# A change to a kernel

A Trainium2 kernel in raw Bass. Each change is traced through the code before it is run; then its result is given, and at the end why.

## The inputs

From the reference program:

~~~python
kernel_name = 'mk_gnn_ffn_d1_gnn_r64_a5ac6f'
~~~

The reference program's inputs, by name, type and shape:

~~~text
x: float32 [10000, 512]
src: int32 [2500]
dst: int32 [2500]
edge_attr_128: float32 [2500, 128]
L0_gnn_W1: float32 [512, 640]
L0_gnn_b1: float32 [512]
L0_gnn_W2: float32 [512, 512]
L0_gnn_b2: float32 [512]
L0_gnn_W_ih: float32 [1536, 512]
L0_gnn_W_hh: float32 [1536, 512]
L0_gnn_b_ih: float32 [1536]
L0_gnn_b_hh: float32 [1536]
L0_gnn_gamma: float32 [512]
L0_gnn_beta: float32 [512]
L0_gnn_run_mean: float32 [512]
L0_gnn_run_var: float32 [512]
L0_ffn_Wg: float32 [512, 8]
L0_ffn_bg: float32 [8]
L0_ffn_W1: float32 [8, 512, 32]
L0_ffn_b1: float32 [8, 32]
L0_ffn_W2: float32 [8, 32, 512]
L0_ffn_b2: float32 [8, 512]
L0_ffn_Ws1: float32 [512, 32]
L0_ffn_bs1: float32 [32]
L0_ffn_Ws2: float32 [32, 512]
L0_ffn_bs2: float32 [512]
~~~

## The kernel

This version passes the check below. Parts that the changes do not touch are left out, as marked.

~~~python
import concourse.bass as bass
from concourse import mybir
F32 = mybir.dt.float32
F32R = mybir.dt.float32r
I32 = mybir.dt.int32
U32 = mybir.dt.uint32
ALU = mybir.AluOpType
ACT = mybir.ActivationFunctionType
# ... lines 9 to 16 stand in the diff
    E = R * EC
# ... lines 18 to 26 stand in the diff
    V = HS + NE + 1
    SUP = 4
    NSUP = EC // SUP
# ... lines 30 to 36 stand in the diff
    assert SUP % GS == 0
    cursor = [(nc.sbuf_base + 63) // 64 * 64]
    def place(name, shape, dt=F32):
        size = 4
        for n in shape[1:]:
            size *= n
        at = cursor[0]
        cursor[0] = (at + size + 31) // 32 * 32
        return nc.alloc_sbuf_tensor_at(name, list(shape), dt, offset=at)
# ... lines 46 to 50 left out
        at = cursor[0] - (size + 31) // 32 * 32
# ... lines 52 to 63 left out
    f1_lo, f1_raw = place_low("f1_lo", [P, DK, F1])
    region_f2 = cursor[0]
    f2_hi = place("f2_hi", [P, KF, D], F32R)
    f2_lo, f2_raw = place_low("f2_lo", [P, KF - 1, D])
    region_a = cursor[0]
    whh_hi = place("whh_hi", [P, DK, G3], F32R)
    whh_lo, whh_raw = place_low("whh_lo", [P, DK, G3])
    region_b = cursor[0]
    bank = [nc.alloc_psum_tensor(f"bank{k}", [P, 512], F32) for k in range(8)]
    def sem(name):
        return nc.alloc_semaphore(name)
    def wait_from(eng, s, n):
        if not isinstance(n, int) or n > 0:
            eng.wait_ge(s, n)
    held = {e: sem(f"held_{e}") for e in ("pool", "dve")}
    cursor[0] = region_f
    same = place("same", [R, SUP, SW], F32R)
    paired = place("paired", [R, GE, 8, 8])
    group_paired = place("group_paired", [R, NSUP, SUP, SUP])
    assert cursor[0] <= region_f2
    cursor[0] = region_f2
    msg_hi = place("msg_hi", [R, SUP, D], F32R)
    assert cursor[0] <= region_a
    cursor[0] = region_a
# ... lines 88 to 91 left out
    xs = place("xs", [R, SUP, D])
    row_i = place("row_i", [R, SW], I32)
    b2_row = place("b2_row", [R, D])
    assert cursor[0] <= region_b
# ... lines 96 to 101 stand in the diff
    a_lo = place("a_lo", [P, DK, SW], F32R)
    region_g = cursor[0]
    g_out = place("g_out", [R, GS, G3])
    region_bias = cursor[0]
    ig_bias = place("ig_bias", [R, G3])
    src_i = place("src_i", [R, EC], I32)
# ... lines 108 to 113 stand in the diff
    node_init = place("node_init", [R, NT], I32)
# ... lines 115 to 117 left out
    nm_e = place("nm_e", [R, SUP])
# ... lines 119 to 139 stand in the diff
    region_e = cursor[0]
    m_hi = place("m_hi", [P, K1, SW], F32R)
    m_lo, m_raw = place_low("m_lo", [P, K1, SW])
    r_hi = place("r_hi", [P, DK, SW], F32R)
# ... lines 144 to 151 stand in the diff
    b2_in = sem("b2_in")
    dst_in = sem("dst_in")
    consts = sem("consts")
    iotas = sem("iotas")
# ... lines 156 to 163 left out
    f1_in = sem("f1_in")
    f2_in = sem("f2_in")
    f2_set = sem("f2_set")
# ... lines 167 to 172 left out
    whh_hi_done = sem("whh_hi_done")
    whh_lo_done = sem("whh_lo_done")
# ... lines 175 to 179 left out
    row_in = sem("row_in")
    dst_f_done = sem("dst_f_done")
    table_init = sem("table_init")
    xs_in = [sem(f"xs_in{j}") for j in range(SUP)]
# ... lines 184 to 189 left out
    t_e = sem("t_e")
# ... lines 191 to 202 left out
    same_done = sem("same_done")
    agg = sem("agg")
    a_hi_done = sem("a_hi_done")
# ... lines 206 to 213 stand in the diff
    all_dst_in = sem("all_dst_in")
# ... lines 215 to 221 stand in the diff
    table_in = sem("table_in")
    w1v = w1t.rearrange("(k p) n -> p k n", p=P)
# ... lines 224 to 242 stand in the diff
    assert FIRST % UNROLL == 0
    cursor[0] = region_e
    slot_at = place("slot_at", [R, 2], I32)
# ... lines 246 to 254 left out
    neg_mean = {k: place(f"neg_mean{k}", [R, 1]) for k in (1, 2)}
# ... lines 256 to 261 stand in the diff
    hn_raw = place("hn_raw", [R, 2, D])
# ... lines 263 to 279 left out
    hid = place("hid", [R, 2, KF * P])
    extra = place("extra", [R, V])
# ... lines 282 to 294 left out
    hid_set = sem("hid_set")
# ... lines 296 to 357 left out
        def first(self, k):
            return isinstance(self.i, int) and self.t + k == 0
# ... lines 360 to 397 left out
    def turn(pe, to, rows_of, chunks):
        for k in range(chunks):
            last = pe.transpose(to[:, k * R:(k + 1) * R], rows_of[:, k * P:(k + 1) * P], ident[0:R, 0:R])
        return last
    def turn_h(pe, p):
# ... lines 403 to 422 stand in the diff
            def attributes(g):
                wait_from(sp, l1, DK * g)
                sp.dma_start(m_raw[:, K1 - 1, :], attr_t[:, g * SW:(g + 1) * SW]).then_inc(attr_in, 16)
            def destinations(g):
                sp.wait_ge(same_done, SUP * g)
# ... lines 428 to 434 stand in the diff
            sp.dma_start(w1_raw[:, 3:K1, :], w1v[:, 3:K1, :]).then_inc(w1_in[1], 16)
            sp.wait_ge(xs_in[SUP - 1], 16)
# ... lines 437 to 444 stand in the diff
                sp.dma_start(bn_cols[:, n, :], of.rearrange("(p k) -> p k", p=P)).then_inc(bn_in, 16)
            for k in range(DK):
# ... lines 447 to 452 stand in the diff
            sp.dma_start(slot_of_node[0:N, :].rearrange("(p t) o -> p (t o)", t=NT), node_init[:, :])\
                .then_inc(table_init, 16)
            destinations(1)
            sp.wait_ge(bn_step, 5)
            sp.dma_start(bn_rows.rearrange("n (p k) -> p n k", p=P), bn_cols[:, 0:2, :]).then_inc(bn_out, 16)
# ... lines 458 to 465 stand in the diff
            for g in range(1, NSUP - 1):
# ... lines 467 to 473 left out
            sp.wait_ge(l2, EC)
            sp.wait_ge(msg_done, EC)
            for t in range(2):
                sp.dma_start(xt[:, t, :], x_tiles[:, t, :]).then_inc(x_in[t], 16)
            for k in range(DK):
                sp.dma_start(whh_raw[:, k, :], whhv[:, k, :]).then_inc(whh_in[k], 16)
# ... lines 480 to 490 stand in the diff
            for j in range(SUP):
                store(SUP * (NSUP - 1) + j)
# ... lines 493 to 505 stand in the diff
                pool.wait_ge(rs_ready, g + 1)
                pool.tensor_tensor(nmr_e[:, :], nm_e[:, :], rs_e[:, :], ALU.mult).then_inc(nmr_ready, 1)
            def enter(c):
# ... lines 509 to 546 stand in the diff
            pool.wait_ge(bn_step, 2)
            pool.tensor_tensor(bn_gamma, bn_gamma, bn_var, ALU.mult).then_inc(bn_step, 1)
            pool.wait_ge(bn_step, 3)
            pool.tensor_tensor(bn_mean, bn_mean, bn_gamma, ALU.mult).then_inc(bn_step, 1)
            pool.wait_ge(bn_step, 4)
            pool.tensor_tensor(bn_beta, bn_beta, bn_mean, ALU.subtract).then_inc(bn_step, 1)
            entered = 0
# ... lines 554 to 570 stand in the diff
                return act.activation(hi, raw, ACT.Copy)
            def normalise(g):
                act.wait_ge(nmr_ready, g + 1)
                for j in range(SUP):
                    act.activation(xs[:, j, :], xs[:, j, :], ACT.Identity, bias=nmr_e[:, j:j + 1],
# ... lines 576 to 645 left out
# ... lines 646 to 654 stand in the diff
            def lo_of(lo, raw, hi):
                return dve.tensor_tensor(lo, raw, hi.bitcast(F32), ALU.subtract)
            def stats(g):
                wait_from(dve, nmr_ready, g)
                for j in range(SUP):
                    dve.wait_ge(xs_in[j], 16 * (g + 1))
# ... lines 661 to 670 left out
            def transposed_lo(g, j):
                dve.wait_ge(t_hi, SUP * g + j + 1)
                dve.tensor_tensor(m_lo[:, 0:DK, j * R:(j + 1) * R],
                                  bank[2 + j % 2][:, 0:DK * R].rearrange("p (k r) -> p k r", k=DK),
                                  m_hi[:, 0:DK, j * R:(j + 1) * R].bitcast(F32), ALU.subtract).then_inc(t_lo, 1)
            def layer1(g, b):
# ... lines 677 to 682 stand in the diff
                    dve.tensor_scalar(same[:, i, :], row_i[:, :], dst_f[:, SUP * g + i:SUP * g + i + 1], None,
                                      ALU.is_equal).then_inc(same_done, 1)
            def messages(g, j):
                dve.wait_ge(l2, SUP * g + j + 1)
                wait_from(dve, agg, DK * g)
# ... lines 688 to 698 left out
            def sums_lo(g):
                for f in range(DK):
                    dve.wait_ge(a_hi_done, DK * g + f + 1)
# ... lines 702 to 776 stand in the diff
# ... lines 777 to 781 left out
            lo_of(w2_lo[:, :, :], w2_raw[:, :, :], w2_hi[:, :, :]).then_inc(w2_lo_done, 1)
            dve.wait_ge(dst_in, 16)
# ... lines 784 to 795 stand in the diff
# ... lines 796 to 803 left out
            dve.tensor_tensor(ig_bias[:, 0:2 * D], ig_bias[:, 0:2 * D], ig_bhh[:, :], ALU.add).then_inc(bias_done, 1)
# ... lines 805 to 815 stand in the diff
                for b in range(DK):
                    layer1(g, b)
                    if g == 1:
# ... lines 819 to 824 stand in the diff
# ... lines 825 to 839 left out
            dve.tensor_scalar(is_lo[:, 0:1], is_lo[:, 0:1], float(2 * V), None, ALU.is_lt).then_inc(is_lo_step, 1)
            dve.wait_ge(is_lo_step, 3)
            dve.tensor_tensor(is_lo[:, 0:1], is_lo[:, 0:1], is_lo[:, 1:2], ALU.mult).then_inc(is_lo_step, 1)
            dve.wait_ge(is_lo_step, 4)
            dve.tensor_scalar(is_lo[:, 1:2], is_lo[:, 0:1], -1.0, 1.0, ALU.mult, ALU.add).then_inc(is_lo_step, 1)
# ... lines 845 to 877 stand in the diff
        @block.tensor
        def _(pe):
            def transposes(g, j):
                pe.wait_ge(h_e, SUP * g + j + 1)
                wait_from(pe, t_lo, SUP * g + j - 1)
                for k in range(DK):
                    last = pe.transpose(bank[2 + j % 2][:, k * R:(k + 1) * R], xs[:, j, k * P:(k + 1) * P],
# ... lines 885 to 921 left out
            def sums(g):
                pe.wait_ge(same_done, SUP * (g + 1))
                pe.wait_ge(msg_lo_done, SUP * (g + 1))
                for f in range(DK):
                    wait_from(pe, a_lo_done, DK * g + f - 1)
                    n = 0
                    for i in range(SUP):
                        for m in (msg_hi, msg_lo):
                            last = pe.matmul(bank[4 + f % 2][:, 0:SW], m[:, i, f * P:(f + 1) * P], same[:, i, :],
                                             start=n == 0, stop=n == 2 * SUP - 1)
                            n += 1
                    last.then_inc(agg, 1)
            def product(g, j):
                if j == 0:
# ... lines 936 to 943 stand in the diff
                            pe.wait_ge(wih_lo_done, k + 1)
                        for a, w in ((a_hi, wih_hi), (a_hi, wih_lo), (a_lo, wih_hi)):
                            last = pe.matmul(to[0:R, :], a[:, k, j * R:(j + 1) * R], w[:, k, q * D:(q + 1) * D],
# ... lines 947 to 971 left out
            for j in range(SUP - 1):
# ... lines 973 to 978 stand in the diff
        def _(sp):
            def store(t, s):
                at = t if isinstance(t, int) else sp.snap(t)
# ... lines 982 to 999 left out
        def _(pool):
            def gather(p, k):
                s, t = p.slot(k), p.t
                pool.tensor_copy(slot_at[:, s:s + 1], node_slot[:, bass.ds(t + k, 1)]).then_inc(slot_copied, 1)
                pool.wait_ge(slot_copied, t + k + 1).then_inc(held["pool"], 1)
                pool.indirect_dma_start(out=gates[:, s, :], out_offset=None, in_=gates_in,
                                        in_offset=bass.IndirectOffsetOnAxis(ap=slot_at[:, s:s + 1], axis=0),
                                        ).then_inc(gates_loaded[s], 16)
# ... lines 1008 to 1018 left out
            def body(p):
# ... lines 1020 to 1041 left out
                if p.has(2):
                    norm(p, 2, 1)
                    if p.has(0):
                        pool.wait_ge(n_pre_done, t + 1)
                        pool.wait_ge(r_pre_done, t + 1)
# ... lines 1047 to 1068 stand in the diff
            def body(p):
# ... lines 1070 to 1268 left out
def kernel(x, src, dst, edge_attr_128, L0_gnn_W1, L0_gnn_b1, L0_gnn_W2, L0_gnn_b2, L0_gnn_W_ih, L0_gnn_W_hh,
           L0_gnn_b_ih, L0_gnn_b_hh, L0_gnn_gamma, L0_gnn_beta, L0_gnn_run_mean, L0_gnn_run_var, L0_ffn_Wg,
           L0_ffn_bg, L0_ffn_W1, L0_ffn_b1, L0_ffn_W2, L0_ffn_b2, L0_ffn_Ws1, L0_ffn_bs1, L0_ffn_Ws2, L0_ffn_bs2):
    import numpy as np
    import concourse.bacc as bacc
    from concourse.bass_utils import run_bass_kernel_spmd
    rows, edge_tiles, sup = 125, 20, 4
# ... lines 1276 to 1291 stand in the diff
            for k, v in arrays.items()]
    out = nc.dram_tensor("out", tuple(np.asarray(x).shape), F32, kind="ExternalOutput").ap()
    gnn_ffn(nc, *args, out)
    result = run_bass_kernel_spmd(nc, [arrays], core_ids=[0])
    return result.results[0]["out"]
~~~

## The check

Each version is built for the chip and then run in the instruction-level simulator with its race detector on. The run must end, and the outputs must be finite and agree with the reference within bounds. A version can fail by a data race, a semaphore race, a deadlock, NaN or inf, wrong values, a read of memory that it has not written, or a refusal by the build. The simulator fills memory that was never written with NaN and refuses most reads of bytes that still belong to an earlier tile.

## Change 1, to the kernel above

~~~diff
--- before.py
+++ after.py
@@ -9,8 +9,8 @@
 AX_X = mybir.AxisListType.X
 P = 128
 EPS = 1e-5
-def gnn_ffn(nc, x, src, dst, dst_rows, attr_t, w1t, b1, w2t, b2, wih_t, whh_t, b_ih, b_hh, gamma, beta,
-            run_mean, run_var, wg, bg, ew1, eb1, ew2, eb2, ws1, bs1, ws2, bs2, out):
+def gnn_ffn(nc, x, src, dst, dst_rows, dst_back, attr_t, w1t, b1, w2t, b2, wih_t, whh_t, b_ih, b_hh, gamma, beta,
+            run_mean, run_var, f1w, bg, eb1, bs1, f2w, out):
     N, D = x.shape
     R, EC = src.shape
     NT = N // R
@@ -18,9 +18,7 @@
     DK = D // P
     K1 = w1t.shape[0] // P
     G3 = 3 * D
-    NE = wg.shape[1]
-    HE = ew1.shape[1]
-    HS = ws1.shape[1]
+    NE, HE, HS = bg.shape[0], eb1.shape[0], bs1.shape[0]
     HF = HE // NE
     F1 = NE + HE + HS
     KF = 3
@@ -30,7 +28,7 @@
     SW = SUP * R
     GE = (EC + 7) // 8
     assert N == R * NT and EC == SUP * NSUP and HE == (KF - 1) * P and 3 * V <= P and NT % 2 == 0
-    gates_in = nc.dram_tensor("gates_in", (E + R + SW, G3), F32, kind="Internal").ap()
+    gates_in = nc.dram_tensor("gates_in", (E + R, G3), F32, kind="Internal").ap()
     bn_rows = nc.dram_tensor("bn_rows", (2, D), F32, kind="Internal").ap()
     slot_of_node = nc.dram_tensor("slot_of_node", (N + E, 1), I32, kind="Internal").ap()
     GS = 2
@@ -96,6 +94,7 @@
     cursor[0] = region_b
     wih_hi = place("wih_hi", [P, DK, G3], F32R)
     wih_lo, wih_raw = place_low("wih_lo", [P, DK, G3])
+    region_msg = cursor[0]
     msg_lo, msg_raw = place_low("msg_lo", [R, SUP, D])
     region_ahi = cursor[0]
     a_hi = place("a_hi", [P, DK, SW], F32R)
@@ -108,6 +107,7 @@
     dst_i = place("dst_i", [R, EC], I32)
     dst_f = place("dst_f", [R, GE * 8])
     gval = place("gval", [R, NSUP, 8])
+    group_base = place("group_base", [R, NSUP, 8])
     bn_cols = place("bn_cols", [P, 4, DK])
     b1_col = place("b1_col", [P, DK])
     is_lo = place("is_lo", [P, 2])
@@ -119,21 +119,20 @@
     rs_e = place("rs_e", [R, SUP])
     nmr_e = place("nmr_e", [R, SUP])
     own_i = place("own_i", [R, EC], I32)
-    own_inv = place("own_inv", [R, EC])
-    own_group_inv = place("own_group_inv", [R, EC])
+    own_end = place("own_end", [R, EC])
     spare_row = place("spare_row", [R, EC])
     spare_node = place("spare_node", [R, EC])
     found = place("found", [R, GE * 8], U32)
     found_f = place("found_f", [R, GE * 8])
-    first_place = place("first_place", [R, GE * 8])
+    last_place = place("last_place", [R, GE * 8])
     group_found = place("group_found", [R, NSUP, 8], U32)
     group_found_f = place("group_found_f", [R, NSUP, 8])
     group_place = place("group_place", [R, EC])
-    is_first = place("is_first", [R, EC])
-    group_first = place("group_first", [R, EC])
+    is_last = place("is_last", [R, EC])
+    has_earlier = place("has_earlier", [R, EC])
     to_row = place("to_row", [R, EC])
     to_node = place("to_node", [R, EC])
-    add_at = place("add_at", [R, EC], I32)
+    carry_at = place("carry_at", [R, EC], I32)
     node_at = place("node_at", [R, EC], I32)
     f2_last = place("f2_last", [P, D])
     f2_last_hi = place("f2_last_hi", [P, D], F32R)
@@ -144,8 +143,8 @@
     r_lo, r_raw = place_low("r_lo", [P, DK, SW])
     assert cursor[0] <= nc.sbuf_usable_end, (cursor[0], nc.sbuf_usable_end)
     all_dst_i = nc.alloc_sbuf_tensor_at("all_dst_i", [R, E], I32, offset=region_g)
-    all_dst = nc.alloc_sbuf_tensor_at("all_dst", [R, E], F32, offset=region_g)
-    assert E <= GS * G3
+    all_dst = nc.alloc_sbuf_tensor_at("all_dst", [R, E + EC], F32, offset=region_g)
+    assert E + EC <= GS * G3
     ig_bhh = nc.alloc_sbuf_tensor_at("ig_bhh", [R, 2 * D], F32, offset=region_ahi)
     src_in = sem("src_in")
     b1_in = sem("b1_in")
@@ -206,8 +205,8 @@
     a_lo_done = sem("a_lo_done")
     g_prod = sem("g_prod")
     g_added = sem("g_added")
-    g_stored = [sem(f"g_stored{s}") for s in range(GS)]
-    g_entered = [sem(f"g_entered{s}") for s in range(GS)]
+    g_stored = [sem(f"g_stored{s}") for s in range(GS + 2)]
+    carried = [sem(f"carried{s}") for s in range(GS + 2)]
     bias_in = sem("bias_in")
     bias_done = sem("bias_done")
     bias_stored = sem("bias_stored")
@@ -215,7 +214,7 @@
     all_dst_done = sem("all_dst_done")
     place_step = sem("place_step")
     group_step = sem("group_step")
-    first_done = sem("first_done")
+    last_done = sem("last_done")
     targets = sem("targets")
     found_all = sem("found_all")
     scattered = sem("scattered")
@@ -224,19 +223,13 @@
     w2v = w2t.rearrange("(k p) n -> p k n", p=P)
     wihv = wih_t.rearrange("(k p) n -> p k n", p=P)
     whhv = whh_t.rearrange("(k p) n -> p k n", p=P)
-    ew1v = ew1.rearrange("(k p) n -> p k n", p=P)
-    ew2v = ew2.rearrange("(k p) n -> p k n", p=P)
-    wgv = wg.rearrange("(k p) n -> p k n", p=P)
-    ws1v = ws1.rearrange("(k p) n -> p k n", p=P)
+    f1v = f1w.rearrange("(k p) n -> p k n", p=P)
+    f2v = f2w.rearrange("(k p) n -> p k n", p=P)
     FW = KF - 1
     rows_of_biases = [
         (hn_bias[:, :], b_hh[2 * D:G3]),
         (f1_bias[:, 0:NE], bg), (f1_bias[:, NE:NE + HE], eb1), (f1_bias[:, NE + HE:F1], bs1),
     ]
-    f1_loads = [(f1_raw[:, :, 0:NE], wgv), (f1_raw[:, :, NE:NE + HE], ew1v), (f1_raw[:, :, NE + HE:F1], ws1v)]
-    f2_loads = [(f2_raw[:, :, :], ew2v)] + [
-        (f2_last[q * V + at:q * V + at + of.shape[0], :], of) for q in range(3)
-        for at, of in ((0, ws2), (HS, eb2), (HS + NE, bs2.rearrange("(o n) -> o n", o=1)))]
     def bcast(v):
         return v.rearrange("(o n) -> o n", o=1).broadcast_to((R, v.shape[0]))
     FIRST, UNROLL = 4, 4
@@ -256,6 +249,7 @@
     rstd = {k: place(f"rstd{k}", [R, 2]) for k in (1, 2)}
     shift = {k: place(f"shift{k}", [R, 2]) for k in (1, 2)}
     one_rstd = place("one_rstd", [R, 2])
+    late_out = [place("late_out0", [R, G3]), nc.alloc_sbuf_tensor_at("late_out1", [R, G3], F32, offset=region_msg)]
     assert cursor[0] <= region_e + 4 * (2 * K1 + 2 * DK) * SW
     cursor[0] = region_b
     gates = place("gates", [R, 2, G3])
@@ -403,20 +397,20 @@
         pe.wait_ge(h_done, p.t + 2)
         wait_from(pe, h_lo_done, p.t + 1)
         turn(pe, b_th, h[:, p.slot(1), :], DK).then_inc(h_turned, 1)
-    def add(pool, c):
-        g = c // SUP
-        if c % SUP == 0:
-            for s in range(GS):
-                pool.wait_ge(g_stored[s], 16 * SUP // GS * g)
-            if g == 1:
-                pool.wait_ge(bias_stored, 16 * (1 + SUP))
-            else:
-                for s in range(GS):
-                    pool.wait_ge(g_entered[s], 16 * SUP // GS * (g - 1))
-        pool.wait_ge(g_added, 3 * (c + 1)).then_inc(held["pool"], 1)
-        pool.indirect_dma_start(out=gates_in, in_=g_out[:, c % GS, :], in_offset=None,
-                                out_offset=bass.IndirectOffsetOnAxis(ap=add_at[:, c:c + 1], axis=0),
-                                compute_op=ALU.add).then_inc(g_entered[c % GS], 16)
+    LAST_BANKS = (1, 3, 4, 5, 6, 7)
+    def slot_of(c):
+        return c % GS if c < EC - SUP or c >= EC - 2 else c - (EC - SUP) + GS
+    def out_of(c):
+        s = slot_of(c)
+        return g_out[:, s, :] if s < GS else late_out[s - GS][:, :]
+    def carries(c):
+        return sum(slot_of(n) == slot_of(c) for n in range(SUP, c + 1))
+    def bank_of(c, q):
+        if c < EC - SUP:
+            return bank[6 + (3 * c + q) % 2]
+        return bank[LAST_BANKS[(3 * (c - EC + SUP) + q) % len(LAST_BANKS)]]
+    def banks_of(c):
+        return 2 if c < EC - SUP else len(LAST_BANKS)
     with nc.Block() as block:
         @block.sync
         def _(sp):
@@ -428,7 +422,7 @@
                 sp.dma_start(row_i[:, :], dst_rows[g:g + 1, :].broadcast_to((R, SW))).then_inc(row_in, 16)
             def store(c):
                 sp.wait_ge(g_added, 3 * (c + 1))
-                sp.dma_start(gates_in[c * R:(c + 1) * R, :], g_out[:, c % GS, :]).then_inc(g_stored[c % GS], 16)
+                sp.dma_start(gates_in[R + c * R:R + (c + 1) * R, :], out_of(c)).then_inc(g_stored[slot_of(c)], 16)
             sp.dma_start(src_i[:, :], src).then_inc(src_in, 16)
             sp.dma_start(w1_raw[:, 0:3, :], w1v[:, 0:3, :]).then_inc(w1_in[0], 16)
             sp.dma_start(m_raw[:, K1 - 1, :], attr_t[:, 0:SW]).then_inc(attr_in, 16)
@@ -437,8 +431,6 @@
             sp.dma_start(b1_col[:, :], b1).then_inc(b1_in, 16)
             sp.dma_start(dst_i[:, :], dst).then_inc(dst_in, 16)
             sp.dma_start(w2_raw[:, :, :], w2v).then_inc(w2_in, 16)
-            sp.dma_start(all_dst_i[:, :],
-                         dst_rows.rearrange("(o g) r -> o (g r)", o=1).broadcast_to((R, E))).then_inc(all_dst_in, 16)
             sp.dma_start(row_i[:, :], dst_rows[0:1, :].broadcast_to((R, SW))).then_inc(row_in, 16)
             sp.dma_start(b2_row[:, :], bcast(b2)).then_inc(b2_in, 16)
             for n, of in enumerate((gamma, beta, run_mean, run_var)):
@@ -447,6 +439,7 @@
                 if k == 2:
                     attributes(1)
                 sp.dma_start(wih_raw[:, k, :], wihv[:, k, :]).then_inc(wih_in[k], 16)
+            sp.dma_start(all_dst_i[:, :], dst_back.broadcast_to((R, E))).then_inc(all_dst_in, 16)
             sp.dma_start(ig_bias[:, :], bcast(b_ih)).then_inc(bias_in, 16)
             sp.dma_start(ig_bhh[:, :], bcast(b_hh[0:2 * D])).then_inc(bias_in, 16)
             sp.wait_ge(iotas, 1)
@@ -458,8 +451,7 @@
             for to, of in rows_of_biases:
                 sp.dma_start(to, bcast(of)).then_inc(bn_back, 16)
             sp.wait_ge(bias_done, 1)
-            for n in range(1 + SUP):
-                sp.dma_start(gates_in[E + n * R:E + (n + 1) * R, :], ig_bias[:, :]).then_inc(bias_stored, 16)
+            sp.dma_start(gates_in[0:R, :], ig_bias[:, :]).then_inc(bias_stored, 16)
             sp.wait_ge(bn_out, 16)
             for n, to in enumerate((bn_scale, bn_shift)):
                 sp.dma_start(to[:, :], bn_rows[n:n + 1, :].broadcast_to((R, D))).then_inc(bn_back, 16)
@@ -480,11 +472,9 @@
             for j in range(2, SUP):
                 store(SUP * (NSUP - 2) + j)
             sp.wait_ge(agg, EC)
-            for to, of in f1_loads:
-                sp.dma_start(to, of).then_inc(f1_in, 16)
-            sp.wait_ge(f2_set, 1)
-            for to, of in f2_loads:
-                sp.dma_start(to, of).then_inc(f2_in, 16)
+            sp.dma_start(f1_raw[:, :, :], f1v).then_inc(f1_in, 16)
+            sp.dma_start(f2_raw[:, :, :], f2v[:, 0:FW, :]).then_inc(f2_in, 16)
+            sp.dma_start(f2_last[:, :], f2v[:, FW, :]).then_inc(f2_in, 16)
             sp.wait_ge(scattered, 16 * EC)
             sp.dma_start(node_slot[:, :], slot_of_node[0:N, :].rearrange("(p t) o -> p (t o)", t=NT))\
                 .then_inc(table_in, 16)
@@ -493,13 +483,27 @@
             sp.wait_ge(bn_back, 16 * (2 + len(rows_of_biases)))
         @block.gpsimd
         def _(pool):
-            def gather_sources(g):
-                for j in range(SUP):
-                    pool.wait_ge(t_e, SUP * (g - 1) + j + 1).then_inc(held["pool"], 1)
-                    pool.indirect_dma_start(out=xs[:, j, :], out_offset=None, in_=x,
-                                            in_offset=bass.IndirectOffsetOnAxis(
-                                                ap=src_i[:, g * SUP + j:g * SUP + j + 1], axis=0),
-                                            ).then_inc(xs_in[j], 16)
+            def gather_source(g, j):
+                wait_from(pool, t_e, SUP * (g - 1) + j + 1)
+                pool.indirect_dma_start(out=xs[:, j, :], out_offset=None, in_=x,
+                                        in_offset=bass.IndirectOffsetOnAxis(
+                                            ap=src_i[:, g * SUP + j:g * SUP + j + 1], axis=0),
+                                        ).then_inc(xs_in[j], 16)
+            def carry(c):
+                g, s = c // SUP, slot_of(c)
+                if c % SUP == 0:
+                    for n in range(GS):
+                        pool.wait_ge(g_stored[n], 16 * SUP // GS * g)
+                    if g == 1:
+                        pool.wait_ge(targets, 2)
+                        pool.wait_ge(bias_stored, 16)
+                    if g == NSUP - 1:
+                        pool.wait_ge(agg, EC)
+                elif g < NSUP - 1 and c % SUP >= GS:
+                    pool.wait_ge(g_stored[s], 16 * (c // GS))
+                pool.indirect_dma_start(out=out_of(c), out_offset=None, in_=gates_in[0:R + g * SW, :],
+                                        in_offset=bass.IndirectOffsetOnAxis(ap=carry_at[:, c:c + 1], axis=0),
+                                        ).then_inc(carried[s], 16)
             def front(g):
                 pool.wait_ge(var_e, g + 1)
                 pool.tensor_tensor(rs_e[:, :], ve_e[:, :], minus_half[0:R, :], ALU.pow).then_inc(rs_ready, 1)
@@ -509,38 +513,36 @@
                 pool.indirect_dma_start(out=slot_of_node, in_=own_i[:, c:c + 1], in_offset=None,
                                         out_offset=bass.IndirectOffsetOnAxis(ap=node_at[:, c:c + 1], axis=0),
                                         ).then_inc(scattered, 16)
-            pool.wait_ge(src_in, 16).then_inc(held["pool"], 1)
+            pool.wait_ge(src_in, 16)
             for j in range(SUP):
-                pool.indirect_dma_start(out=xs[:, j, :], out_offset=None, in_=x,
-                                        in_offset=bass.IndirectOffsetOnAxis(ap=src_i[:, j:j + 1], axis=0),
-                                        ).then_inc(xs_in[j], 16)
+                gather_source(0, j)
             pool.memset(ident[:, :], 0.0).then_inc(consts, 1)
             pool.wait_ge(consts, 1)
             pool.affine_select(out=ident[:, :], in_=ident[:, :], compare_op=ALU.not_equal, fill=1.0, base=0,
                                pattern=[[-1, P]], channel_multiplier=1).then_inc(consts, 1)
             pool.memset(minus_half[:, :], -0.5).then_inc(consts, 1)
-            pool.iota(node_init[:, :], pattern=[[0, NT]], base=E, channel_multiplier=1).then_inc(iotas, 1)
+            pool.iota(node_init[:, :], pattern=[[0, NT]], base=0, channel_multiplier=1).then_inc(iotas, 1)
             pool.iota(is_lo[:, :], pattern=[[0, 2]], base=0, channel_multiplier=1,
                       allow_small_or_imprecise_dtypes=True).then_inc(is_lo_step, 1)
             pool.wait_ge(consts, 3)
             front(0)
-            pool.iota(own_i[:, :], pattern=[[R, EC]], base=0, channel_multiplier=1).then_inc(iotas, 1)
-            pool.iota(own_inv[:, :], pattern=[[-R, EC]], base=E, channel_multiplier=-1,
+            pool.iota(own_i[:, :], pattern=[[R, EC]], base=R, channel_multiplier=1).then_inc(iotas, 1)
+            pool.iota(own_end[:, :], pattern=[[R, EC]], base=1, channel_multiplier=1,
                       allow_small_or_imprecise_dtypes=True).then_inc(iotas, 1)
             pool.iota(spare_node[:, :], pattern=[[R, EC]], base=N, channel_multiplier=1,
                       allow_small_or_imprecise_dtypes=True).then_inc(iotas, 1)
-            for j in range(SUP):
-                at = slice(j, EC, SUP)
-                pool.iota(own_group_inv[:, at], pattern=[[0, NSUP]], base=SW - j * R, channel_multiplier=-1,
-                          allow_small_or_imprecise_dtypes=True).then_inc(iotas, 1)
-                pool.iota(spare_row[:, at], pattern=[[0, NSUP]], base=E + R + j * R, channel_multiplier=1,
-                          allow_small_or_imprecise_dtypes=True).then_inc(iotas, 1)
+            pool.iota(spare_row[:, :], pattern=[[0, EC]], base=1 - R, channel_multiplier=1,
+                      allow_small_or_imprecise_dtypes=True).then_inc(iotas, 1)
+            pool.iota(group_base[:, :, :], pattern=[[SW, NSUP], [0, 8]], base=0, channel_multiplier=0,
+                      allow_small_or_imprecise_dtypes=True).then_inc(iotas, 1)
             pool.iota(iota8[:, :], pattern=[[1, NE]], base=0, channel_multiplier=0,
                       allow_small_or_imprecise_dtypes=True).then_inc(iotas, 1)
             pool.memset(ones_col[:, :], 1.0).then_inc(iotas, 1)
-            gather_sources(1)
+            for j in range(SUP):
+                gather_source(1, j)
             front(1)
-            gather_sources(2)
+            for j in range(SUP):
+                gather_source(2, j)
             bn_gamma, bn_beta, bn_mean, bn_var = (bn_cols[:, n, :] for n in range(4))
             pool.wait_ge(bn_step, 1)
             pool.tensor_tensor(bn_var, bn_var, minus_half[:, :], ALU.pow).then_inc(bn_step, 1)
@@ -554,17 +556,21 @@
             for g in range(1, NSUP):
                 if g + 1 < NSUP:
                     front(g + 1)
-                for j in range(SUP):
-                    if g >= 2:
-                        add(pool, SUP * (g - 1) + j)
-                    if j == 1 and g + 2 < NSUP:
-                        gather_sources(g + 2)
+                for half in range(2):
+                    for j in range(2 * half, 2 * half + 2):
+                        if g >= 2:
+                            carry(SUP * (g - 1) + j)
+                    for j in range(2 * half, 2 * half + 2):
+                        if g + 2 < NSUP:
+                            gather_source(g + 2, j)
                 if g == 1:
                     pool.wait_ge(targets, 2)
-                    pool.wait_ge(table_init, 16).then_inc(held["pool"], 1)
+                    pool.wait_ge(table_init, 16)
                 while entered < min(EC, 7 * g):
                     enter(entered)
                     entered += 1
+            for j in range(SUP):
+                carry(EC - SUP + j)
         @block.scalar
         def _(act):
             def hi_of(hi, raw):
@@ -646,9 +652,9 @@
             for k in range(DK):
                 act.wait_ge(whh_in[k], 16)
                 hi_of(whh_hi[:, k, :], whh_raw[:, k, :]).then_inc(whh_hi_done, 1)
-            act.wait_ge(f1_in, 16 * len(f1_loads))
+            act.wait_ge(f1_in, 16)
             hi_of(f1_hi[:, :, :], f1_raw[:, :, :]).then_inc(f_hi_done, 1)
-            act.wait_ge(f2_in, 16 * len(f2_loads))
+            act.wait_ge(f2_in, 32)
             hi_of(f2_hi[:, 0:FW, :], f2_raw[:, :, :]).then_inc(f_hi_done, 1)
         @block.vector
         def _(dve):
@@ -677,6 +683,8 @@
                 dve.wait_ge(r_hi_done, DK * g + b + 1)
                 lo_of(r_lo[:, b, :], r_raw[:, b, :], r_hi[:, b, :]).then_inc(r_lo_done, 1)
             def compare(g):
+                if g == 0:
+                    dve.wait_ge(dst_f_done, 4)
                 dve.wait_ge(row_in, 16 * (g + 1))
                 wait_from(dve, agg, DK * g)
                 for i in range(SUP):
@@ -702,75 +710,76 @@
                     dve.tensor_tensor(a_lo[:, f, :], bank[4 + f % 2][:, 0:SW], a_hi[:, f, :].bitcast(F32),
                                       ALU.subtract).then_inc(a_lo_done, 1)
             def take_gates(c, q):
-                if q == 0 and c >= GS:
+                at = slice(q * D, (q + 1) * D)
+                before = ig_bias[:, at]
+                if c >= SUP:
+                    before = out_of(c)[:, at]
+                    if q == 0:
+                        dve.wait_ge(carried[slot_of(c)], 16 * carries(c))
+                elif q == 0 and c >= GS:
                     dve.wait_ge(g_stored[c % GS], 16 * (c // GS))
-                    wait_from(dve, g_entered[c % GS], 16 * (c // GS - SUP // GS))
                 dve.wait_ge(g_prod, 3 * c + q + 1)
-                dve.scalar_tensor_tensor(g_out[:, c % GS, q * D:(q + 1) * D], ig_bias[:, q * D:(q + 1) * D],
-                                         is_first[:, c:c + 1], bank[6 + (3 * c + q) % 2][0:R, :],
-                                         ALU.mult, ALU.add).then_inc(g_added, 1)
+                dve.tensor_tensor(out_of(c)[:, at], bank_of(c, q)[0:R, :], before, ALU.add).then_inc(g_added, 1)
             def find(q):
-                dve.max_index(found[:, 8 * q:8 * q + 8], dst_f[:, 8 * q:8 * q + 8], all_dst[:, :])\
+                dve.max_index(found[:, 8 * q:8 * q + 8], dst_f[:, 8 * q:8 * q + 8], all_dst[:, 0:E])\
                     .then_inc(found_all, 1)
-            def find_in_group(g):
-                dve.max_index(group_found[:, g, :], gval[:, g, :], all_dst[:, g * SW:(g + 1) * SW])\
+            def find_before(g):
+                dve.max_index(group_found[:, g, :], gval[:, g, :], all_dst[:, E - g * SW:E + EC])\
                     .then_inc(found_all, 1)
-            def first_places():
-                dve.wait_ge(found_all, GE + NSUP)
+            def last_places():
+                dve.wait_ge(iotas, 8)
+                dve.wait_ge(found_all, GE + NSUP - 1)
                 dve.tensor_copy(found_f[:, :], found[:, :]).then_inc(place_step, 1)
-                dve.tensor_copy(group_found_f[:, :, :], group_found[:, :, :]).then_inc(group_step, 1)
+                dve.tensor_copy(group_found_f[:, 1:NSUP, :], group_found[:, 1:NSUP, :]).then_inc(group_step, 1)
                 eights = dst_f[:, :].rearrange("p (q i) -> p q i", i=8)
                 dve.tensor_tensor(paired[:, :, :, :], eights.unsqueeze(3).broadcast_to((R, GE, 8, 8)),
                                   eights.unsqueeze(2).broadcast_to((R, GE, 8, 8)), ALU.is_equal).then_inc(place_step, 1)
-                fours = gval[:, :, 0:SUP]
-                dve.tensor_tensor(group_paired[:, :, :, :], fours.unsqueeze(3).broadcast_to((R, NSUP, SUP, SUP)),
-                                  fours.unsqueeze(2).broadcast_to((R, NSUP, SUP, SUP)), ALU.is_equal)\
+                fours = gval[:, 1:NSUP, 0:SUP]
+                dve.tensor_tensor(group_paired[:, 1:NSUP, :, :],
+                                  fours.unsqueeze(3).broadcast_to((R, NSUP - 1, SUP, SUP)),
+                                  fours.unsqueeze(2).broadcast_to((R, NSUP - 1, SUP, SUP)), ALU.is_equal)\
                     .then_inc(group_step, 1)
                 dve.wait_ge(place_step, 2)
                 dve.tensor_scalar(found_f[:, :], found_f[:, :], -1.0, float(E), ALU.mult, ALU.add).then_inc(place_step, 1)
                 dve.wait_ge(group_step, 2)
-                dve.tensor_scalar(group_found_f[:, :, :], group_found_f[:, :, :], -1.0, float(SW), ALU.mult, ALU.add)\
-                    .then_inc(group_step, 1)
+                dve.tensor_tensor(group_found_f[:, 1:NSUP, :], group_base[:, 1:NSUP, :], group_found_f[:, 1:NSUP, :],
+                                  ALU.subtract).then_inc(group_step, 1)
                 dve.wait_ge(place_step, 3)
                 dve.tensor_tensor(paired[:, :, :, :], paired[:, :, :, :],
                                   found_f[:, :].rearrange("p (q i) -> p q i", i=8).unsqueeze(2)
                                   .broadcast_to((R, GE, 8, 8)), ALU.mult).then_inc(place_step, 1)
                 dve.wait_ge(group_step, 3)
-                dve.tensor_tensor(group_paired[:, :, :, :], group_paired[:, :, :, :],
-                                  group_found_f[:, :, 0:SUP].unsqueeze(2).broadcast_to((R, NSUP, SUP, SUP)), ALU.mult)\
-                    .then_inc(group_step, 1)
+                dve.tensor_tensor(group_paired[:, 1:NSUP, :, :], group_paired[:, 1:NSUP, :, :],
+                                  group_found_f[:, 1:NSUP, 0:SUP].unsqueeze(2).broadcast_to((R, NSUP - 1, SUP, SUP)),
+                                  ALU.mult).then_inc(group_step, 1)
                 dve.wait_ge(place_step, 4)
-                dve.tensor_reduce(first_place[:, :].rearrange("p (q i) -> p q i", i=8), paired[:, :, :, :], AX_X, ALU.max)\
+                dve.tensor_reduce(last_place[:, :].rearrange("p (q i) -> p q i", i=8), paired[:, :, :, :], AX_X, ALU.max)\
                     .then_inc(place_step, 1)
                 dve.wait_ge(group_step, 4)
-                dve.tensor_reduce(group_place[:, :].rearrange("p (g i) -> p g i", i=SUP), group_paired[:, :, :, :], AX_X,
-                                  ALU.max).then_inc(group_step, 1)
-                dve.wait_ge(iotas, 12)
+                dve.tensor_reduce(group_place[:, SUP:EC].rearrange("p (g i) -> p g i", i=SUP),
+                                  group_paired[:, 1:NSUP, :, :], AX_X, ALU.max).then_inc(group_step, 1)
                 dve.wait_ge(place_step, 5)
-                dve.tensor_tensor(is_first[:, :], first_place[:, 0:EC], own_inv[:, :], ALU.is_equal).then_inc(first_done, 1)
-                dve.tensor_scalar(to_row[:, :], first_place[:, 0:EC], -1.0, float(E), ALU.mult, ALU.add)\
-                    .then_inc(place_step, 1)
+                dve.tensor_tensor(is_last[:, :], last_place[:, 0:EC], own_end[:, :], ALU.is_equal).then_inc(last_done, 1)
+                dve.tensor_tensor(to_node[:, :], dst_f[:, 0:EC], spare_node[:, :], ALU.subtract).then_inc(last_done, 1)
                 dve.wait_ge(group_step, 5)
-                dve.tensor_tensor(group_first[:, :], group_place[:, :], own_group_inv[:, :], ALU.is_equal)\
+                dve.tensor_scalar(has_earlier[:, SUP:EC], group_place[:, SUP:EC], 0.0, None, ALU.is_gt)\
                     .then_inc(group_step, 1)
-                dve.tensor_tensor(to_node[:, :], dst_f[:, 0:EC], spare_node[:, :], ALU.subtract).then_inc(first_done, 1)
-                dve.wait_ge(place_step, 6)
-                dve.tensor_tensor(to_row[:, :], to_row[:, :], spare_row[:, :], ALU.subtract).then_inc(place_step, 1)
-                dve.wait_ge(group_step, 6)
-                dve.wait_ge(first_done, 2)
-                dve.tensor_tensor(group_first[:, :], group_first[:, :], is_first[:, :], ALU.subtract)\
+                dve.tensor_tensor(to_row[:, SUP:EC], group_place[:, SUP:EC], spare_row[:, SUP:EC], ALU.subtract)\
                     .then_inc(group_step, 1)
-                dve.tensor_tensor(to_node[:, :], to_node[:, :], is_first[:, :], ALU.mult).then_inc(first_done, 1)
+                dve.wait_ge(last_done, 2)
+                dve.tensor_tensor(to_node[:, :], to_node[:, :], is_last[:, :], ALU.mult).then_inc(last_done, 1)
                 dve.wait_ge(group_step, 7)
-                dve.wait_ge(place_step, 7)
-                dve.tensor_tensor(to_row[:, :], to_row[:, :], group_first[:, :], ALU.mult).then_inc(place_step, 1)
-                dve.wait_ge(first_done, 3)
+                dve.tensor_tensor(to_row[:, SUP:EC], to_row[:, SUP:EC], has_earlier[:, SUP:EC], ALU.mult)\
+                    .then_inc(group_step, 1)
+                dve.wait_ge(last_done, 3)
                 dve.tensor_tensor(node_at[:, :], to_node[:, :], spare_node[:, :], ALU.add).then_inc(targets, 1)
-                dve.wait_ge(place_step, 8)
-                dve.tensor_tensor(add_at[:, :], to_row[:, :], spare_row[:, :], ALU.add).then_inc(targets, 1)
+                dve.wait_ge(group_step, 8)
+                dve.tensor_tensor(to_row[:, SUP:EC], to_row[:, SUP:EC], spare_row[:, SUP:EC], ALU.add)\
+                    .then_inc(group_step, 1)
+                dve.wait_ge(group_step, 9)
+                dve.tensor_scalar(carry_at[:, SUP:EC], to_row[:, SUP:EC], float(R - 1), None, ALU.add).then_inc(targets, 1)
             dve.memset(dst_f[:, :], -1.0).then_inc(dst_f_done, 1)
             dve.memset(gval[:, :, :], -1.0).then_inc(dst_f_done, 1)
-            dve.memset(f2_last[:, :], 0.0).then_inc(f2_set, 1)
             for n, at in enumerate((slice(0, 3), slice(3, K1))):
                 dve.wait_ge(w1_hi_done, n + 1)
                 lo_of(w1_lo[:, at, :], w1_raw[:, at, :], w1_hi[:, at, :]).then_inc(w1_lo_done, 1)
@@ -784,12 +793,7 @@
             dve.wait_ge(dst_f_done, 2)
             dve.tensor_copy(dst_f[:, 0:EC], dst_i[:, :]).then_inc(dst_f_done, 1)
             dve.tensor_copy(gval[:, :, 0:SUP], dst_i[:, :].rearrange("p (g j) -> p g j", j=SUP)).then_inc(dst_f_done, 1)
-            dve.wait_ge(all_dst_in, 16)
-            dve.tensor_copy(all_dst[:, :], all_dst_i[:, :]).then_inc(all_dst_done, 1)
             layer1(0, 0)
-            dve.wait_ge(dst_f_done, 4)
-            dve.wait_ge(all_dst_done, 1).then_inc(held["dve"], 1)
-            find(0)
             layer1(0, 1)
             layer1(0, 2)
             layer1(0, 3)
@@ -805,11 +809,6 @@
             dve.wait_ge(bn_in, 64)
             dve.tensor_scalar(bn_cols[:, 3, :], bn_cols[:, 3, :], EPS, None, ALU.add).then_inc(bn_step, 1)
             sums_lo(0)
-            find(1)
-            find(2)
-            for g in range(NSUP):
-                find_in_group(g)
-            first_places()
             for g in range(1, NSUP):
                 if g + 1 < NSUP:
                     stats(g + 1)
@@ -819,6 +818,16 @@
                         dve.wait_ge(wih_hi_done, b + 1)
                         lo_of(wih_lo[:, b, :], wih_raw[:, b, :], wih_hi[:, b, :]).then_inc(wih_lo_done, 1)
                 compare(g)
+                if g == 1:
+                    dve.wait_ge(all_dst_in, 16)
+                    dve.tensor_copy(all_dst[:, 0:E], all_dst_i[:, :]).then_inc(all_dst_done, 1)
+                    dve.tensor_copy(all_dst[:, E:E + EC], dst_f[:, 0:EC]).then_inc(all_dst_done, 1)
+                    dve.wait_ge(all_dst_done, 2).then_inc(held["dve"], 1)
+                    for q in range(GE):
+                        find(q)
+                    for n in range(1, NSUP):
+                        find_before(n)
+                    last_places()
                 for q in range(3):
                     take_gates(SUP * (g - 1), q)
                 if g + 1 < NSUP:
@@ -845,33 +854,31 @@
             dve.wait_ge(is_lo_step, 5)
             first_norm(dve, Period(0, -FIRST - 2))
             first_norm(dve, Period(0, -FIRST - 1))
-            last = SUP * (NSUP - 1)
+            for k in range(DK):
+                dve.wait_ge(whh_hi_done, k + 1)
+                lo_of(whh_lo[:, k, :], whh_raw[:, k, :], whh_hi[:, k, :]).then_inc(whh_lo_done, 1)
+            last = EC - SUP
             for q in range(3):
                 take_gates(last, q)
-                dve.wait_ge(whh_hi_done, q + 1)
-                lo_of(whh_lo[:, q, :], whh_raw[:, q, :], whh_hi[:, q, :]).then_inc(whh_lo_done, 1)
-            take_gates(last + 1, 0)
-            dve.wait_ge(whh_hi_done, DK)
-            lo_of(whh_lo[:, DK - 1, :], whh_raw[:, DK - 1, :], whh_hi[:, DK - 1, :]).then_inc(whh_lo_done, 1)
-            take_gates(last + 1, 1)
             dve.wait_ge(f_hi_done, 1)
             lo_of(f1_lo[:, :, :], f1_raw[:, :, :], f1_hi[:, :, :]).then_inc(f_lo_done, 1)
-            take_gates(last + 1, 2)
-            take_gates(last + 2, 0)
+            for q in range(3):
+                take_gates(last + 1, q)
             dve.wait_ge(f_hi_done, 2)
             lo_of(f2_lo[:, :, :], f2_raw[:, :, :], f2_hi[:, 0:FW, :]).then_inc(f_lo_done, 1)
-            take_gates(last + 2, 1)
-            dve.wait_ge(f2_in, 16 * len(f2_loads))
+            for q in range(2):
+                take_gates(last + 2, q)
+            dve.wait_ge(f2_in, 32)
             dve.tensor_copy(f2_last_hi[:, :], f2_last[:, :]).then_inc(f2_step, 1)
             dve.wait_ge(f2_step, 1)
             dve.tensor_tensor(f2_last[:, :], f2_last[:, :], f2_last_hi[:, :].bitcast(F32), ALU.subtract)\
                 .then_inc(f2_step, 1)
             dve.wait_ge(f2_step, 2)
             dve.tensor_scalar(f2_last[:, :], f2_last[:, :], is_lo[:, 0:1], None, ALU.mult).then_inc(f2_step, 1)
-            take_gates(last + 2, 2)
             dve.wait_ge(f2_step, 3)
             dve.scalar_tensor_tensor(f2_hi[:, FW, :], f2_last_hi[:, :].bitcast(F32), is_lo[:, 1:2], f2_last[:, :],
                                      ALU.mult, ALU.add).then_inc(f_lo_done, 1)
+            take_gates(last + 2, 2)
             h_low(dve, Period(0, -FIRST - 1))
             for q in range(3):
                 take_gates(last + 3, q)
@@ -936,8 +943,8 @@
                     pe.wait_ge(a_lo_done, DK * (g + 1))
                 c = SUP * g + j
                 for q in range(3):
-                    wait_from(pe, g_added, 3 * c + q - 1)
-                    to = bank[6 + (3 * c + q) % 2]
+                    wait_from(pe, g_added, 3 * c + q + 1 - banks_of(c))
+                    to = bank_of(c, q)
                     n = 0
                     for k in range(DK):
                         if c == 0 and q == 0:
@@ -973,6 +980,7 @@
                 product(NSUP - 1, j)
             turn_h(pe, Period(0, -FIRST - 1))
             product(NSUP - 1, SUP - 1)
+            pe.wait_ge(g_added, 3 * EC - 3)
             pe.wait_ge(whh_lo_done, DK)
             pe.wait_ge(f_lo_done, 3)
         @block.sync
@@ -1047,22 +1055,21 @@
                         pool.wait_ge(z_pre_done, t + 1).then_inc(held["pool"], 1)
                     if not p.early(2):
                         gather(p, 2)
-                    if p.first(1):
-                        for j in range(SUP):
-                            add(pool, EC - SUP + j)
-                        for s in range(GS):
-                            pool.wait_ge(g_stored[s], 16 * (EC // GS))
-                            pool.wait_ge(g_entered[s], 16 * ((EC - SUP) // GS))
-                        for s in range(2):
-                            pool.memset(hid[:, s, HE + 3 * V:KF * P], 0.0).then_inc(hid_set, 1)
-                        pool.memset(extra[:, V - 1:V], 0.5).then_inc(hid_set, 1)
-                        pool.wait_ge(table_in, 16)
-                        gather(p, 1)
-                        gather(p, 2)
                     s = p.slot(2)
                     pool.wait_ge(x_h_done, t + 3)
                     wait_from(pool, x1_done, t + 1)
                     pool.tensor_tensor(x_h_b[:, s, :], x_h[:, s, :], bn_shift[:, :], ALU.add).then_inc(x_h_b_done, 1)
+                if p.first(1):
+                    for s in range(GS):
+                        pool.wait_ge(g_stored[s], 16 * (EC - 2) // GS)
+                    for s in range(GS, GS + 2):
+                        pool.wait_ge(g_stored[s], 16)
+                    for s in range(2):
+                        pool.memset(hid[:, s, HE + 3 * V:KF * P], 0.0).then_inc(hid_set, 1)
+                    pool.memset(extra[:, V - 1:V], 0.5).then_inc(hid_set, 1)
+                    pool.wait_ge(table_in, 16)
+                    gather(p, 1)
+                    gather(p, 2)
             periods(pool, body)
         @block.scalar
         def _(act):
@@ -1276,16 +1283,19 @@
     src, dst, attr = np.asarray(src), np.asarray(dst), np.asarray(edge_attr_128)
     w1, w2 = np.asarray(L0_ffn_W1), np.asarray(L0_ffn_W2)
     by_row = dst.reshape(rows, edge_tiles)
+    last = [np.asarray(L0_ffn_Ws2), np.asarray(L0_ffn_b2), np.asarray(L0_ffn_bs2).reshape(1, -1)]
+    lasts = sum(v.shape[0] for v in last)
     arrays = dict(
         x=x, src=src.reshape(rows, edge_tiles), dst=by_row,
-        dst_rows=by_row.T.reshape(edge_tiles // sup, sup * rows),
+        dst_rows=by_row.T.reshape(edge_tiles // sup, sup * rows), dst_back=by_row.T.reshape(1, -1)[:, ::-1],
         attr_t=attr.reshape(rows, edge_tiles, -1).transpose(2, 1, 0).reshape(attr.shape[1], -1),
         w1t=np.asarray(L0_gnn_W1).T, b1=np.asarray(L0_gnn_b1).reshape(-1, 128).T, w2t=np.asarray(L0_gnn_W2).T, b2=L0_gnn_b2,
         wih_t=np.asarray(L0_gnn_W_ih).T, whh_t=np.asarray(L0_gnn_W_hh).T, b_ih=L0_gnn_b_ih, b_hh=L0_gnn_b_hh,
         gamma=L0_gnn_gamma, beta=L0_gnn_beta, run_mean=L0_gnn_run_mean, run_var=L0_gnn_run_var,
-        wg=L0_ffn_Wg, bg=L0_ffn_bg, ew1=w1.transpose(1, 0, 2).reshape(w1.shape[1], -1),
-        eb1=np.asarray(L0_ffn_b1).reshape(-1), ew2=w2.reshape(-1, w2.shape[2]), eb2=L0_ffn_b2,
-        ws1=L0_ffn_Ws1, bs1=L0_ffn_bs1, ws2=L0_ffn_Ws2, bs2=L0_ffn_bs2)
+        f1w=np.concatenate([np.asarray(L0_ffn_Wg), w1.transpose(1, 0, 2).reshape(w1.shape[1], -1),
+                            np.asarray(L0_ffn_Ws1)], axis=1),
+        bg=L0_ffn_bg, eb1=np.asarray(L0_ffn_b1).reshape(-1), bs1=L0_ffn_bs1,
+        f2w=np.concatenate([w2.reshape(-1, w2.shape[2])] + 3 * last + [np.zeros((128 - 3 * lasts, w2.shape[2]), w2.dtype)]))
     arrays = {f"in_{k}": np.ascontiguousarray(v) for k, v in arrays.items()}
     nc = bacc.Bacc("TRN2", target_bir_lowering=False, num_devices=1)
     args = [nc.dram_tensor(k, v.shape, mybir.dt.from_np(v.dtype), kind="ExternalInput").ap()
~~~

### Trace

1. Hunks in order.
- Signature and shapes: `f1w` and `f2w` replace separate weights, and `dst_back` is new.
- `gates_in`: E+R rows, bias rows first.
- `region_msg`, `group_base`, and the renamed index tiles.
- `all_dst` widens to E+EC columns at `region_g`.
- `g_stored` and `carried`: four semaphores each.
- `late_out`: one tile in `region_e`, one at `region_msg`.
- `add` goes; `slot_of`, `out_of`, `carries`, `bank_of` and `banks_of` come.
- SP: bias once, whole weight loads, `all_dst_i` later.
- Pool: `gather_source`, `carry`, iotas, several `held` increments dropped.
- ACT: new f1/f2 counts.
- DVE: `take_gates`, `find_before`, `last_places`, a reordered tail.
- PE: six banks for the last group and a wait at `3 * EC - 3`.
- Second pool block: the `first(1)` code moves.
- Host: concatenations.

2. Numbers: R=125, EC=20, SUP=4, NSUP=5, E=2500, SW=500. `sums` adds DK to `agg` per group and `h_hi`-style loops use `DK`; the layer1 calls 0 to 3 and G3=3D point to DK=4, D=512, so `agg` ends at 20 = EC.

3. Does the new index arithmetic name the right row? `dst_back` is reversed, so index i holds edge 2499-i. `E - found` is edge+1, and `own_end` is 125c+p+1, so `is_last` marks the last edge of a node. For group g the slice starts at E-500g, where index i is edge 500g-1-i, and `group_base` minus i is edge+1. With no earlier edge, the match falls in the tail of own values at i >= 500g, giving at most 0; `has_earlier` is then 0. Then `to_row` is 0 plus `spare_row` (p-124), plus 124, which is p: the bias row. With an earlier edge the row is edge+125, exactly where `store` writes, `R + c * R`. Repeated values in one group are handled by the max over `group_paired`. Columns of -1 enter only unused places. `own_i` with base 125 and `node_init` with base 0 agree with this layout, so untouched nodes get bias rows.

4. Is the sum right? `same` makes each row hold its group's total for its node, and `carry` reads the running total before the group. Group 0 starts from `ig_bias`. Duplicates inside a group all hold the same new total, so any earlier one is a correct source. The values hold.

5. Are `last_places` counts reachable? The iotas are node_init, own_i, own_end, spare_node, spare_row, group_base, iota8 and ones_col: 8, which is the wait. `found_all` gets GE=3 plus 4 = `GE + NSUP - 1`. `group_step` runs copy 1, pair 2, subtract 3, multiply 4, reduce 5, has_earlier 6, to_row 7, multiply 8, add 9; the waits 2, 3, 4, 5, 7, 8 and 9 each match their producer. `place_step` ends at 5 and `last_done` at 3. `targets` reaches 2. Printed waits on the old count of 12 are gone; other lines that may wait on `iotas` are left out.

6. Does `all_dst` collide with `g_out`? 2520 columns fit in 3072. The finds run in g=1 before `take_gates(0)`, and `last_places` waits `found_all` before that. `all_dst_done` is awaited at 2 before the first `max_index`. `compare(0)` runs earlier and now waits `dst_f_done` 4 itself, replacing the wait that left with `find(0)`. Closed.

7. Slots of `carry`. For c=4 pool waits both `g_stored` at 32, `targets` 2 and `bias_stored` 16; c=5 uses slot 1, covered by the same waits. For c=6, `g_stored[0]` at 48 means c=0, 2 and 4 stored. For c=16 both reach 128, all sixteen stored, plus `agg` 20. Slots for 16 to 19 are 2, 3, 0, 1, so no further wait is needed. `carries(18)` counts 4, 6, 8, 10, 12, 14, 18 = 7, seven DMAs on `carried[0]`. The DMA page of the Trainium skill warns about two DMAs in flight sharing one semaphore. Here carry(6) follows store(4), which follows the wait for carry(4), so one is in flight at a time.

8. DRAM overlap: a carry of group g reads rows below 125+500g, while stores of group g write from there upward. Earlier stores are awaited at the group's first carry. Disjoint.

9. Could pool and DVE form a cycle? In pool trip g=2, carry(6) follows gathers that need `t_e` 14. Of `t_lo`, `transposes(3,1)` needs only 12, from group 2, not group 3. carry(7) needs store(5), hence `take_gates(5)`. Then gathers (4,2) and (4,3) follow, and they are only needed by `stats(4)` in DVE trip 3. Before the change the reuse of a slot in `take_gates(6)` already required store(4). The interleaving of PE and of SP's stores inside the loop is left out, but no printed line makes take_gates(4) or (5) depend on the second half of the gathers. At the end SP does store(14) and store(15), then f1/f2, then `scattered`. All entries are issued by trip 3 (7, 14, 20), before carries 16 to 19, so SP is released. No printed cycle.

10. Late tiles. `late_out0` lies on r tiles and `late_out1` on `msg_lo`. `carry(16)` waits `agg` 20, and `sums(4)` waits `msg_lo_done` 20, which follows layer 2, so the old readers have finished. `late_out1` needs 6144 bytes of the 8192 of `msg_lo`. The room for `late_out0` is asserted, and the tiles around it are partly left out.

11. PSUM: products 48 to 59 use banks 1,3,4,5,6,7 twice. Product 52 goes to bank 6 and waits `g_added` 47, covering product 46; product 53 goes to bank 7 and waits 48, covering 47. Banks 4 and 5 were drained under `a_lo_done` 20. Banks 1 and 3 belong to earlier layers whose evacuation precedes `sums(4)`. The PE page states matmuls run in program order. After 57 additions only products 57 to 59 remain, banks 5, 6, 7; which banks the second phase takes first is left out.

12. `take_gates` adds a PSUM and an SBUF operand on the vector engine; the PSUM page allows one PSUM input. Output equals the second input exactly. The f2 DMAs total 32 and f1 totals 16, matching the waits; `f2w` has 256+128 = 384 rows, so the removed memset is replaced by zero rows.

13. Dropped `held` increments: for `src_in`, `t_e` and `table_init` the `wait_ge` itself stays ahead of its indirect DMA. What the increment did in the builder is not printed; the Trainium skill does not say. The moved `first(1)` code waits 144 on slots 0 and 1 (nine stores each) and 16 on the late slots, then gathers with `slot_copied` 1 and 2.

14. No printed fault survives. The riskiest access is the carry into `late_out1` over `msg_lo`, closed by `pool.wait_ge(agg, EC)`. Residual risk lies in the second phase's use of bank 5 and in the left-out waits. The forecast is a pass.

Verdict before the run: it passes the check (chance of passing: 72 in 100).

### Result

The version passed the check. It also gave the right result on a Trainium2 chip.

## Why change 1 passed

A near version failed with a data race:

~~~text
RaceCondition: Single-core race (core 0)
READ(dst_f_91) without proper synchronization with prior op WRITE(dst_f_91) which is DVE instruction #21, but this READ is only synchronized with DVE instructions through #19.
Prior Instruction I-914 : DVE TensorCopy wait:S[dst_f_done]>=2 out=[dt.float32@dst_f_91_set:[[24, 125], [1, 20]]] in=[dt.int32@dst_i_90_set:[[20, 125], [1, 20]]]  update:S[dst_f_done]++1
[cut]
~~~

From that version to this one (the hunks that bear on the fault; 5 others are left out):

~~~diff
--- before.py
+++ after.py
@@ -684,4 +684,6 @@
                 lo_of(r_lo[:, b, :], r_raw[:, b, :], r_hi[:, b, :]).then_inc(r_lo_done, 1)
             def compare(g):
+                if g == 0:
+                    dve.wait_ge(dst_f_done, 4)
                 dve.wait_ge(row_in, 16 * (g + 1))
                 wait_from(dve, agg, DK * g)
@@ -819,5 +821,4 @@
                 if g == 1:
                     dve.wait_ge(all_dst_in, 16)
-                    dve.wait_ge(dst_f_done, 4)
                     dve.tensor_copy(all_dst[:, 0:E], all_dst_i[:, :]).then_inc(all_dst_done, 1)
                     dve.tensor_copy(all_dst[:, E:E + EC], dst_f[:, 0:EC]).then_inc(all_dst_done, 1)
~~~

The place most easily broken is the first read of `dst_f`. The old order held `dve.wait_ge(dst_f_done, 4)` just before `find(0)`, ahead of the later reads. Moving the finds to `g == 1` takes that wait away from group 0. The passing version puts it back inside `compare`, under `if g == 0:`. `dst_f_done` gets two memset increments, a third from `dve.tensor_copy(dst_f[:, 0:EC], dst_i[:, :])` and a fourth from the `gval` copy, so 4 means both copies have completed.

The near version had the wait only under `if g == 1:`, before the `all_dst` copies. Its message names the prior write: `DVE TensorCopy wait:S[dst_f_done]>=2`, writing 125 by 20 floats of `dst_f`, which is that copy. The printed part of the message does not name the reader; it is likely the `tensor_scalar` in `compare(0)`, which takes a column of `dst_f` as its scalar.

The deciding rule is in the message and on the VectorE skill page: order on one vector queue does not make a read after a write safe, and a per-partition scalar operand can be read stale. The five other hunks between the two versions are not printed; their separate effect is not run.

The trace in hindsight. The forecast was right. Step 6 decided it: `compare(0)` now waits `dst_f_done` at 4 itself, "replacing the wait that left with `find(0)`", exactly where the near version raced. Step 14 ranked the carry into `late_out1` riskier.

Step 12 is false in "Output equals the second input exactly": for `c` 0 to 3 the second input is `ig_bias[:, at]`, while the output is a slice of `g_out`. Only `c >= SUP` works in place.

Left-out lines or guesses carried step 9's no-cycle claim, step 11's evacuation of banks 1 and 3, and part of step 10's `late_out0`. The pass settles these for the simulator, with step 11's bank 5 and step 13's dropped `held` increments. The chip run gave the right result.

To carry over. When a block that contained a semaphore wait is moved later on one engine, list the reads that stayed behind and check that each still has a wait or an explicit drain covering its writer, even when writer and reader share the vector queue.
